# Reordering the phase-A trip body across ACT, DVE and PE: probability transposes, router steps and group-norm rounding moved earlier

A Trainium2 kernel in raw Bass, reviewed for correctness before it was run.

## The reference

~~~python
import numpy as np
import jax
import jax.numpy as jnp
def _softmax(x, axis=-1):
    return jax.nn.softmax(x, axis=axis)
def _gelu(x):
    return jax.nn.gelu(x, approximate=True)
def _silu(x):
    return jax.nn.silu(x)
def _sigmoid(x):
    return jax.nn.sigmoid(x)
def _layernorm(x, axis=-1, eps=1e-05):
    m = jnp.mean(x, axis=axis, keepdims=True)
    v = jnp.var(x, axis=axis, keepdims=True)
    return (x - m) / jnp.sqrt(v + eps)
def _scatter_add(tgt, idx, src, axis=0):
    return tgt.at[idx].add(src)
def _segment_sum(src, seg, n):
    return jax.ops.segment_sum(src, seg, n)
kernel_name = 'mk_early_fusion_d1_tok_img768_r4_2cabc1'
def setup_inputs(seed: int=0):
    np.random.seed(seed)
    _w = jnp.asarray
    def _rec_inputs():
        import jax
        import jax.numpy as jnp
        _rk = jax.random.key(seed)
        x = -0.000222058 + 0.999998 * jax.random.normal(jax.random.fold_in(_rk, 1), (8, 3, 96, 96), jnp.float32)
        txt = 0.00051943 + 0.577438 * jax.random.normal(jax.random.fold_in(_rk, 2), (8, 512, 192), jnp.float32)
        return (x, txt)
    x, txt = _rec_inputs()
    def _L0_tok_setup():
        import jax, jax.numpy as jnp
        import numpy as np
        PATCH = 16
        EMBED = 192
        key = jax.random.key(seed)
        k1, k2, k3 = jax.random.split(key, 3)
        B, C, H, W_ = (32, 3, 128, 128)
        patch_dim = C * PATCH * PATCH
        images = jax.random.normal(k1, (B, C, H, W_), dtype=jnp.float32)
        bound = 1.0 / np.sqrt(patch_dim)
        W = jax.random.uniform(k2, (EMBED, patch_dim), dtype=jnp.float32, minval=-bound, maxval=bound)
        b = jax.random.uniform(k3, (EMBED,), dtype=jnp.float32, minval=-bound, maxval=bound)
        return {'images': images, 'W': W, 'b': b}
    _L0_tok_all = _L0_tok_setup()
    _L0_tok_in = {k: v for k, v in _L0_tok_all.items() if k in ('W', 'b')}
    del _L0_tok_all
    def _L0_attn_setup():
        import jax, jax.numpy as jnp
        import numpy as np
        D_MODEL = 192
        NUM_HEADS = 3
        HEAD_DIM = D_MODEL // NUM_HEADS
        GN_EPS = 1e-05
        def _xavier(key, shape, gain=0.5):
            fan_in, fan_out = (shape[1], shape[0])
            a = gain * np.sqrt(6.0 / (fan_in + fan_out))
            return jax.random.uniform(key, shape, jnp.float32, -a, a)
        key = jax.random.key(seed)
        ks = jax.random.split(key, 5)
        x = jax.random.normal(ks[0], (4, 512, D_MODEL), jnp.float32)
        Wq = _xavier(ks[1], (D_MODEL, D_MODEL))
        Wk = _xavier(ks[2], (D_MODEL, D_MODEL))
        Wv = _xavier(ks[3], (D_MODEL, D_MODEL))
        Wo = _xavier(ks[4], (D_MODEL, D_MODEL))
        gammas = jnp.array([0.9, 0.95, 0.99], jnp.float32)
        gn_weight = jnp.ones((D_MODEL,), jnp.float32)
        gn_bias = jnp.zeros((D_MODEL,), jnp.float32)
        return {'x': x, 'Wq': Wq, 'Wk': Wk, 'Wv': Wv, 'Wo': Wo, 'gammas': gammas, 'gn_weight': gn_weight, 'gn_bias': gn_bias}
    _L0_attn_all = _L0_attn_setup()
    _L0_attn_in = {k: v for k, v in _L0_attn_all.items() if k in ('Wq', 'Wk', 'Wv', 'Wo', 'gammas', 'gn_weight', 'gn_bias')}
    del _L0_attn_all
    def _L0_ffn_setup():
        import jax, jax.numpy as jnp
        import numpy as np
        N_EMBD = 192
        EXPERT_SIZES = [(8, 128), (8, 256)]
        TOP_K = 8
        NORM_TOPK_PROB = True
        EXPERT_WIDTHS = []
        for cnt, w in EXPERT_SIZES:
            EXPERT_WIDTHS += [w] * cnt
        EXPERT_OFFSETS = np.concatenate([[0], np.cumsum(EXPERT_WIDTHS)]).astype(np.int64)
        NUM_EXPERTS = len(EXPERT_WIDTHS)
        TOTAL_WIDTH = int(EXPERT_OFFSETS[-1])
        key = jax.random.key(seed)
        k1, k2, k3, k4 = jax.random.split(key, 4)
        x = jax.random.normal(k1, (1, 512, N_EMBD), dtype=jnp.float32)
        router_w = jax.random.normal(k2, (NUM_EXPERTS, N_EMBD), dtype=jnp.float32) * 0.02
        w1 = jnp.clip(jax.random.normal(k3, (N_EMBD, TOTAL_WIDTH), dtype=jnp.float32) * 0.02, -0.06, 0.06)
        w2 = jnp.clip(jax.random.normal(k4, (TOTAL_WIDTH, N_EMBD), dtype=jnp.float32) * 0.02, -0.06, 0.06)
        return {'x': x, 'router_w': router_w, 'w1': w1, 'w2': w2}
    _L0_ffn_all = _L0_ffn_setup()
    _L0_ffn_in = {k: v for k, v in _L0_ffn_all.items() if k in ('router_w', 'w1', 'w2')}
    del _L0_ffn_all
    return {'x': x, 'txt': txt, 'L0_tok_W': _L0_tok_in['W'], 'L0_tok_b': _L0_tok_in['b'], 'L0_attn_Wq': _L0_attn_in['Wq'], 'L0_attn_Wk': _L0_attn_in['Wk'], 'L0_attn_Wv': _L0_attn_in['Wv'], 'L0_attn_Wo': _L0_attn_in['Wo'], 'L0_attn_gammas': _L0_attn_in['gammas'], 'L0_attn_gn_weight': _L0_attn_in['gn_weight'], 'L0_attn_gn_bias': _L0_attn_in['gn_bias'], 'L0_ffn_router_w': _L0_ffn_in['router_w'], 'L0_ffn_w1': _L0_ffn_in['w1'], 'L0_ffn_w2': _L0_ffn_in['w2']}
def reference(x, txt, L0_tok_W, L0_tok_b, L0_attn_Wq, L0_attn_Wk, L0_attn_Wv, L0_attn_Wo, L0_attn_gammas, L0_attn_gn_weight, L0_attn_gn_bias, L0_ffn_router_w, L0_ffn_w1, L0_ffn_w2):
    import jax
    import jax.numpy as jnp
    def _L0_tok_ref(images, W, b):
        import jax, jax.numpy as jnp
        import numpy as np
        PATCH = 16
        EMBED = 192
        B, C, H, Wd = images.shape
        nh, nw = (H // PATCH, Wd // PATCH)
        p = images.reshape(B, C, nh, PATCH, nw, PATCH)
        p = p.transpose(0, 2, 4, 1, 3, 5).reshape(B, nh * nw, C * PATCH * PATCH)
        return jnp.einsum('bnd,ed->bne', p, W) + b
    def _L0_attn_ref(x, Wq, Wk, Wv, Wo, gammas, gn_weight, gn_bias):
        import jax, jax.numpy as jnp
        import numpy as np
        D_MODEL = 192
        NUM_HEADS = 3
        HEAD_DIM = D_MODEL // NUM_HEADS
        GN_EPS = 1e-05
        def _xavier(key, shape, gain=0.5):
            fan_in, fan_out = (shape[1], shape[0])
            a = gain * np.sqrt(6.0 / (fan_in + fan_out))
            return jax.random.uniform(key, shape, jnp.float32, -a, a)
        B, L, D = x.shape
        H = gammas.shape[0]
        hd = D // H
        q = (x @ Wq.T).reshape(B, L, H, hd)
        k = (x @ Wk.T).reshape(B, L, H, hd)
        v = (x @ Wv.T).reshape(B, L, H, hd)
        scores = jnp.einsum('blhe,bmhe->bhlm', q, k) / jnp.sqrt(jnp.float32(hd))
        pos = jnp.arange(L)
        diff = pos[None, :] - pos[:, None]
        mask = diff >= 0
        dclip = jnp.maximum(diff, 0).astype(jnp.float32)
        decay = jnp.where(mask, gammas[:, None, None] ** dclip, 0.0)
        scores = scores * decay[None]
        weights = jax.nn.softmax(scores, axis=-1)
        o = jnp.einsum('bhlm,bmhe->blhe', weights, v)
        mean = o.mean(axis=(1, 3), keepdims=True)
        var = o.var(axis=(1, 3), keepdims=True)
        o = (o - mean) / jnp.sqrt(var + GN_EPS)
        y = o.reshape(B, L, D) * gn_weight + gn_bias
        return y @ Wo.T
    def _L0_ffn_ref(x, router_w, w1, w2):
        import jax, jax.numpy as jnp
        import numpy as np
        N_EMBD = 192
        EXPERT_SIZES = [(8, 128), (8, 256)]
        TOP_K = 8
        NORM_TOPK_PROB = True
        EXPERT_WIDTHS = []
        for cnt, w in EXPERT_SIZES:
            EXPERT_WIDTHS += [w] * cnt
        EXPERT_OFFSETS = np.concatenate([[0], np.cumsum(EXPERT_WIDTHS)]).astype(np.int64)
        NUM_EXPERTS = len(EXPERT_WIDTHS)
        TOTAL_WIDTH = int(EXPERT_OFFSETS[-1])
        B, S, D = x.shape
        xt = x.reshape(-1, D)
        T = xt.shape[0]
        logits = jnp.einsum('td,ed->te', xt, router_w)
        probs = jax.nn.softmax(logits, axis=-1)
        topk_w, topk_idx = jax.lax.top_k(probs, TOP_K)
        if NORM_TOPK_PROB:
            topk_w = topk_w / jnp.sum(topk_w, axis=-1, keepdims=True)
        comb = jnp.zeros((T, NUM_EXPERTS), dtype=xt.dtype)
        comb = comb.at[jnp.arange(T)[:, None], topk_idx].add(topk_w)
        out = jnp.zeros_like(xt)
        for e in range(NUM_EXPERTS):
            off = int(EXPERT_OFFSETS[e])
            wd = EXPERT_WIDTHS[e]
            h = jax.nn.gelu(xt @ w1[:, off:off + wd])
            out = out + comb[:, e:e + 1] * (h @ w2[off:off + wd, :])
        return out.reshape(B, S, D)
    h = _L0_tok_ref(x, L0_tok_W, L0_tok_b)
    h = jnp.concatenate([h, txt], axis=1)
    h = h + _L0_attn_ref(_layernorm(h, axis=-1), L0_attn_Wq, L0_attn_Wk, L0_attn_Wv, L0_attn_Wo, L0_attn_gammas, L0_attn_gn_weight, L0_attn_gn_bias)
    h = h + _L0_ffn_ref(_layernorm(h, axis=-1), L0_ffn_router_w, L0_ffn_w1, L0_ffn_w2)
    return h
_drawn_inputs = setup_inputs
def setup_inputs(seed=0):
    import zlib
    import numpy as np
    out = dict(_drawn_inputs(seed))
    spreads = {'L0_attn_gn_weight': (1.0, 0.2), 'L0_attn_gn_bias': (0.0, 0.1)}
    factors = {'L0_ffn_router_w': 4.151, 'L0_ffn_w1': 2.967, 'L0_ffn_w2': 2.931}
    for name, (base, spread) in spreads.items():
        noise = np.random.default_rng([zlib.crc32(name.encode()), seed]).standard_normal(out[name].shape)
        drawn = base * np.exp(spread * noise) if base else spread * noise
        out[name] = jnp.asarray(drawn.astype(out[name].dtype))
    for name, factor in factors.items():
        out[name] = (out[name] * factor).astype(out[name].dtype)
    return out
~~~

## The kernel before

This version passed the check below.

Parts that the change does not touch are left out, as marked.

~~~python
from contextlib import ExitStack
import concourse.bass as bass
from concourse import mybir
F32 = mybir.dt.float32
F32R = mybir.dt.float32r
ALU = mybir.AluOpType
ACT = mybir.ActivationFunctionType
AX = mybir.AxisListType
P = 128
B = 8
D = 192
IMG = 36
TXT = 512
L = IMG + TXT
NT = -(-L // P)
LAST = L - (NT - 1) * P
HALF = L // 2
H = 3
HD = D // H
KT = 6
EPS = 1e-5
NEG = -3.0e38
SUMS = 64
KEY_LAST = SUMS + NT - 1
LX = (NT - 1) * P + KEY_LAST
WIDTH = [LX - I * P for I in range(NT)]
OFF = [sum(WIDTH[:I]) for I in range(NT)]
PW = sum(WIDTH)
E = 16
EW = [128] * 8 + [256] * 8
TILE_E = [e for e in range(E) for _ in range(EW[e] // P)]
NW = len(TILE_E)
LAST_OF = [max(k for k in range(NW) if TILE_E[k] == e) for e in range(E)]
TOPK = 8
W1_SHARE = NW * P // B
W2_PART = NW // 4
CREDIT = 1
QK_W, V_W, O_W, R_W = 512, 256, D, E
AW = QK_W + V_W + O_W + R_W
DECAY_L = 127 + L + 1
def rows(I):
    return P if I < NT - 1 else LAST
def nth(b, per, k):
    return b * per + k
def early_fusion(nc, patches, txt, tok_w, tok_b, gammas, gn_w, gn_b, attn_w, w1, w2, out):
    ctx = ExitStack()
    phase_a, staging = ExitStack(), ExitStack()
    def sb(name, shape, dt=F32, scope=ctx):
        return scope.enter_context(nc.sbuf_tensor(name, shape, dt))
    def sem(name):
        return ctx.enter_context(nc.semaphore(name))
    with ctx:
        h = sb("h", [P, B, NT, D])
        ident = sb("ident", [P, P])
        ps = ctx.enter_context(nc.psum_tensor("ps", [P, 8, 512], F32))
        psf = ps[:, :, :].rearrange("p b n -> p (b n)")
        def sg(name, shape, dt=F32):
            return sb(name, shape, dt, staging)
        aw_raw = sg("aw_raw", [P, 2, AW])
        pat, tokw = sg("pat", [P, KT, B * IMG]), sg("tokw", [P, KT, D])
# ... lines 61 to 69 left out
        def sa(name, shape, dt=F32):
            return sb(name, shape, dt, phase_a)
        decay = sa("decay", [P, H, L])
        xn = sa("xn", [P, NT, 256])
# ... lines 74 to 87 left out
        xn2 = sa("xn2", [P, NT, 256])
        ot = sa("ot", [P, 2, L])
        y01_hi, y01_lo, y2 = sa("y01_hi", [P, L], F32R), sa("y01_lo", [P, L], F32R), sa("y2", [P, L], F32R)
        x2 = sa("x2", [P, 3, L], F32R)
        lt = sa("lt", [E, NT * P])
# ... lines 93 to 105 left out
        gvar, grstd = sa("gvar", [P, 2]), sa("grstd", [P, 2])
        gscale, gshift, gtmp = sa("gscale", [P, 2]), sa("gshift", [P, 2]), sa("gtmp", [P, 2])
        gsub = sa("gsub", [P, 2])
        lmax, lsub, lexp = sa("lmax", [P, NT]), sa("lsub", [P, NT, E]), sa("lexp", [P, NT, E])
# ... lines 110 to 124 left out
        decay_rows = nc.dram_tensor("decay_rows", [H, P * DECAY_L], F32).ap()
        x2_dram = nc.dram_tensor("x2_dram", [B, P, 3 * L], F32).ap()
        comb_dram = nc.dram_tensor("comb_dram", [B, E, L], F32).ap()
# ... lines 128 to 136 left out
        qk_done, qk_hi, qk_lo = sem("qk_done"), sem("qk_hi"), sem("qk_lo")
        v_done, v_copied = sem("v_done"), sem("v_copied")
        s_done, decayed, nm_ready = sem("s_done"), sem("decayed"), sem("nm_ready")
        exp_done, den_ready, probs_ready = sem("exp_done"), sem("den_ready"), sem("probs_ready")
# ... lines 141 to 143 left out
        gn_part, gn_sum, gn_var, gn_rstd = sem("gn_part"), sem("gn_sum"), sem("gn_var"), sem("gn_rstd")
        y_coeff, y_hi, y_lo = sem("y_coeff"), sem("y_hi"), sem("y_lo")
        wo_done, wo_added, ln2_var, xn2_ready = sem("wo_done"), sem("wo_added"), sem("ln2_var"), sem("xn2_ready")
        x2t_done, x2_hi, x2_lo, x2_stored = sem("x2t_done"), sem("x2_hi"), sem("x2_lo"), sem("x2_stored")
# ... lines 148 to 169 left out
        def tokens(ap, b, I):
            return ap[:rows(I), bass.ds(b, 1), I, :].rearrange("p a d -> p (a d)")
        @block.sync
        def _(sp):
# ... lines 174 to 262 left out
        def _(pool):
# ... lines 264 to 304 left out
            def gn_coefficients(t):
                pool.wait_ge(gn_var, nth(t, 1, 1))
                pool.tensor_tensor(grstd[:, :], gvar[:, :], neg_half[:, 0:2], ALU.pow)
                pool.drain()
                pool.tensor_tensor(gscale[:, :], grstd[:, :], gnw[:, :], ALU.mult)
                pool.drain()
                pool.tensor_tensor(gsub[:, :], gtot[:, :, 0], gscale[:, :], ALU.mult)
                pool.drain()
                pool.tensor_tensor(gshift[:, :], gnb[:, :], gsub[:, :], ALU.subtract).then_inc(y_coeff, 1)
            def second_norm(u):
                rstd_of(u, ln2_var, rstdb, mvb, vepsb, nmrb, ln2_rstd)
# ... lines 316 to 342 left out
        def _(sc_eng):
            a = sc_eng
            def copy(dst, src):
                return a.activation(dst, src, ACT.Copy)
            a.wait_ge(ld_aw, 16)
            copy(aw_hi[:, :, :], aw_raw[:, :, :]).then_inc(aw_hi_ready, 1)
            a.wait_ge(emb_done, 1)
            a.activation(emb[:, 0, :], ps[:, 0, 0:B * IMG], ACT.Identity, bias=tokb[:, 0:1])
            a.activation(emb[0:HD, 1, :], ps[0:HD, 1, 0:B * IMG], ACT.Identity, bias=tokb[0:HD, 1:2]).then_inc(emb_copied, 1)
            def norm_apply(b, rs, nmean, rs_ready, dst, normed):
                a.wait_ge(rs_ready, nth(b, 1, 1))
                for I in range(NT):
                    r = rows(I)
                    last = a.activation(dst[:r, I, 0:D], tokens(h, b, I), ACT.Identity, bias=nmean[:r, I:I + 1],
                                        scale=rs[:r, I:I + 1])
                last.then_inc(normed, 1)
            def x_hi(b):
# ... lines 360 to 363 left out
            def halves(bank):
                return ps[:, bank:bank + 2, 0:HALF]
            def two(ap):
                return ap.rearrange("p (a n) -> p a n", a=2)
            def scale_probs(b):
                a.wait_ge(den_ready, nth(b, 1, 1))
                for I in range(2):
                    t = pr[0][:, OFF[I]:OFF[I] + WIDTH[I]]
                    last = a.activation(t, t, ACT.Copy, scale=inv_den[0][:, I:I + 1])
                last.then_inc(probs_scaled, 1)
            def qk_round(b, tiles):
                for i, (dst, bank) in enumerate(((q01_hi, 6), (k01_hi, 4), (q2, 0), (k2_hi, 2))):
# ... lines 376 to 378 left out
                    copy(two(dst[:, :]), halves(bank)).then_inc(qk_hi, 1)
            def v_copy(b, parts):
                for i, (bank, t0, n) in enumerate(((5, 0, 2), (4, 2, 2), (3, 4, 1))):
                    if i not in parts:
                        continue
                    r = P if n == 2 else KEY_LAST
                    a.wait_ge(v_done, nth(b, 3, i + 1))
                    src = ps[:r, bank, 0:256 * n].rearrange("p (t d) -> p t d", t=n)
                    copy(v[:r, t0:t0 + n, 0:HD], src[:, :, 0:HD])
                    copy(v[:r, t0:t0 + n, P + HD:3 * P], src[:, :, HD:256]).then_inc(v_copied, 1)
            def exps(b, hh, tiles=range(NT)):
                s = hh % 2
                if hh == 0 and not (isinstance(b, int) and b == 0):
                    a.wait_ge(pt_done, nth(b - 1, 4 * H, 4 * H))
                for I in tiles:
                    if I == 0:
                        a.wait_ge(nm_ready, nth(b, 2 * H, 2 * hh + 1))
                    elif I == 1:
                        a.wait_ge(nm_ready, nth(b, 2 * H, 2 * hh + 2))
                        a.activation(zero_score[s][:, :], nm[s][:, :], ACT.Exp)
                    r = rows(I)
                    cols = slice(OFF[I], OFF[I] + WIDTH[I])
                    last = a.activation(pr[s][:r, cols], sc[s][:r, cols], ACT.Exp, bias=nm[s][:r, I:I + 1],
                                        accum_out=row_sum[s][:r, I:I + 1])
                    if I == NT - 1:
                        last.then_inc(exp_done, 1)
            def pt_copy(b, hh, groups=(0, 1, 2, 3)):
                for g in groups:
                    a.wait_ge(pt_done, nth(b, 4 * H, 4 * hh + g + 1))
                    if g == 0:
                        last = copy(pt[:KEY_LAST, 0, :], ps[:KEY_LAST, 5, :])
                    elif g == 1:
                        copy(pt[:KEY_LAST, 1, 0:LAST], ps[:KEY_LAST, 4, 0:LAST])
                        last = copy(pt[:, 1, 64:64 + 3 * P], ps[:, 4, 64:64 + 3 * P])
                    elif g == 2:
                        last = copy(pt[:, 2, :], ps[:, 5, :])
                    else:
                        last = copy(pt[:, 3, 0:3 * P], ps[:, 4, 0:3 * P])
                    last.then_inc(pt_copied, 1)
            def o_copy(b, i):
                a.wait_ge(o_done, nth(b, 2, i + 1))
                if i == 0 and not (isinstance(b, int) and b == 0):
                    a.wait_ge(y_lo, nth(b - 1, 2, 1))
                tail = 64 * i
                copy(ot[:, i, 0:512], ps[:, 6, :])
                copy(ot[:, i, 512:L], ps[:, 7, tail:tail + LAST]).then_inc(o_copied, 1)
            def y_round(t, parts=(0, 1)):
                if 0 in parts:
                    a.wait_ge(y_coeff, nth(t, 1, 1))
                for i in parts:
                    dst = (y01_hi, y2)[i]
                    a.activation(dst[:, :], ot[:, i, :], ACT.Identity, bias=gshift[:, i:i + 1], scale=gscale[:, i:i + 1])
                    a.activation(ot[:, i, :], ot[:, i, :], ACT.Identity, bias=gshift[:, i:i + 1],
                                 scale=gscale[:, i:i + 1]).then_inc(y_hi, 1)
            def x2_round(t, bank):
                a.wait_ge(x2t_done, nth(t, 3, 1))
                a.wait_ge(x2_stored, CREDIT + 16 * t)
                copy(x2[:, 0, 512:L], ps[:, bank, X2_AT:X2_AT + LAST])
                copy(x2[:, 2, 512:L], ps[:, bank, X2_AT + 64:X2_AT + 64 + LAST]).then_inc(x2_hi, 1)
                a.wait_ge(x2t_done, nth(t, 3, 2))
                copy(x2[:, 0, 0:512], ps[:, 6, :]).then_inc(x2_hi, 1)
                a.wait_ge(x2t_done, nth(t, 3, 3))
                copy(x2[:, 2, 0:512], ps[:, 7, :]).then_inc(x2_hi, 1)
            def logits_copy(t):
                a.wait_ge(lg_done, nth(t, 1, 1))
                copy(lt[:, 0:L].rearrange("p (a n) -> p a n", a=2), ps[0:E, 6:8, 0:HALF]).then_inc(lt_copied, 1)
            def logits_exp(t):
                a.wait_ge(l_sub, nth(t, 1, 1))
                a.activation(lexp[:, :, :], lsub[:, :, :], ACT.Exp).then_inc(l_exp, 1)
            def comb_copy(t, bank):
                a.wait_ge(ct_done, nth(t, 1, 1))
                a.wait_ge(ct_stored, CREDIT + 16 * t)
                copy(ct[:, 0:512], ps[0:E, bank, :])
                copy(ct[:, 512:NT * P], ps[0:E, bank + 1, 0:P]).then_inc(ct_copied, 1)
            def body(b, tail, router, more):
                t, u = b - 1, b - 2
                qk_round(b, (0,))
                if tail:
                    scale_probs(t)
                qk_round(b, (1, 2, 3))
                if tail:
                    pt_copy(t, 2)
                if router:
                    norm_apply(u, rstdb, nmrb, ln2_rstd, xn2, ln2_normed)
                exps(b, 0, (0,))
                if tail:
                    o_copy(t, 1)
                exps(b, 0, (1, 2, 3, 4))
                if router:
                    x2_round(u, 1)
                exps(b, 1, (0,))
                v_copy(b, (0,))
                exps(b, 1, (1,))
                v_copy(b, (1,))
                exps(b, 1, (2,))
                v_copy(b, (2,))
                exps(b, 1, (3, 4))
                if router:
                    logits_copy(u)
                pt_copy(b, 0)
                if router:
                    logits_exp(u)
                if more:
                    norm_apply(b + 1, rstd, nmr, ln1_rstd, xn, ln1_normed)
                pt_copy(b, 1, (0, 1))
                if tail:
                    y_round(t, (0,))
                pt_copy(b, 1, (2, 3))
                if tail:
                    y_round(t, (1,))
                exps(b, 2, (0,))
                o_copy(b, 0)
                if not more:
                    exps(b, 2, (1, 2, 3, 4))
                if router:
                    comb_copy(u, 4 if more else 0)
                if more:
                    x_hi(b + 1)
                if more:
                    exps(b, 2, (1, 2, 3, 4))
            def drain(t, u):
                scale_probs(t)
                pt_copy(t, 2)
                o_copy(t, 1)
                y_round(t)
                norm_apply(u, rstdb, nmrb, ln2_rstd, xn2, ln2_normed)
                x2_round(u, 4)
                norm_apply(t, rstdb, nmrb, ln2_rstd, xn2, ln2_normed)
                logits_copy(u)
                logits_exp(u)
                x2_round(t, 4)
                logits_copy(t)
                comb_copy(u, 0)
                logits_exp(t)
                comb_copy(t, 4)
            for s in (x2_stored, ct_stored, ct_copied):
                a.sem_inc(s, CREDIT)
            norm_apply(0, rstd, nmr, ln1_rstd, xn, ln1_normed)
            x_hi(0)
            iterations(a, body)
            drain(B - 1, B - 2)
            end_of_phase_a(a)
            copy(w2_hi[:, 0:W2_PART, :], w2_first[:, :, 0:P])
            copy(w2_r[:, 0:W2_PART, :], w2_first[:, :, P:256]).then_inc(w2_hi_ready, 1)
            def gelu(b, k):
                a.wait_ge(up_done, nth(b, NW, k + 1))
                if k >= 3 or not isinstance(b, int) or b:
                    a.wait_ge(act_lo_ready, nth(b, NW, k - 2))
                a.activation(act[k % 3][:, :, :], ps[:, 2 * (k % 2):2 * (k % 2) + 2, 0:HALF],
                             ACT.Gelu_apprx_tanh).then_inc(gelu_done, 1)
            def act_round(b, k):
                a.wait_ge(gated, nth(b, NW, k + 1))
                if k >= 3 or not isinstance(b, int) or b:
                    a.wait_ge(down_done, nth(b, NW, k - 2))
                copy(act_hi[k % 3][:, :, :], act[k % 3][:, :, :]).then_inc(act_hi_ready, 1)
            def ffn(b, more):
                gelu(b, 2)
                for k in range(2, NW - 1):
                    gelu(b, k + 1)
                    act_round(b, k)
                if more:
                    gelu(b + 1, 0)
                act_round(b, NW - 1)
                if more:
                    act_round(b + 1, 0)
# ... lines 544 to 557 left out
        def _(dve):
# ... lines 559 to 589 left out
            def image_tokens(i):
                return dve.tensor_copy(h[0:IMG, 2 * i:2 * i + 2, 0, :],
                                       ps[0:IMG, 2 + i, 0:2 * D].rearrange("p (b d) -> p b d", b=2))
            dve.wait_ge(ld_h0, 16 * NT)
# ... lines 594 to 604 left out
            for I in range(NT):
                dve.memset(lower_count[:, I:I + 1], float((P - 1) * I))
            def score_padding():
                for t in (0, 1):
                    dve.memset(sc[t][:, :], NEG)
# ... lines 610 to 614 left out
            def sub(dst, src, hi):
                return dve.tensor_tensor(dst, src, hi, ALU.subtract)
            def halves(bank, p0=0):
                return ps[p0:P, bank:bank + 2, 0:HALF]
            def two(ap):
                return ap.rearrange("p (a n) -> p a n", a=2)
            def x_ext(b):
                for i, bank in enumerate((0, 2)):
# ... lines 623 to 640 left out
            def apply_decay(b, hh):
                s = hh % 2
                for I in range(NT):
# ... lines 644 to 652 left out
                    else:
                        src = ps[:r, 3, S_AT[I]:S_AT[I] + n]
                    dve.tensor_tensor_reduce(out=dst, in0=src, in1=tab, scale=1.0 / 8, scalar=0.0 if I else NEG,
                                             op0=ALU.mult, op1=ALU.max,
                                             accum_out=mx[s][:r, I:I + 1]).then_inc(decayed, 1)
                    if I in (0, NT - 1):
                        dve.drain()
                        cols = slice(0, 1) if I == 0 else slice(1, NT)
                        dve.tensor_scalar(nm[s][:, cols], mx[s][:, cols], -1.0, None, ALU.mult).then_inc(nm_ready, 1)
            def normalise(b, hh):
                s = hh % 2
                dve.wait_ge(exp_done, nth(b, H, hh + 1))
# ... lines 665 to 676 left out
            def gn_partial(t):
                dve.wait_ge(o_copied, nth(t, 2, 2))
                for i in range(2):
                    for j in range(2):
                        dve.bn_stats(gst[:, i, 6 * j:6 * j + 6], ot[:, i, j * HALF:(j + 1) * HALF])
                dve.drain()
                for i in range(2):
# ... lines 684 to 697 left out
            def y_rest(t):
                for i, (p0, lo, hi) in enumerate(((0, y01_lo, y01_hi), (HD, y2, y2))):
                    dve.wait_ge(y_hi, nth(t, 2, i + 1))
                    sub(lo[p0:P, :], ot[p0:P, i, :], hi[p0:P, :]).then_inc(y_lo, 1)
            def add_attention(t, banks, parts=(0, 1, 2)):
                for i in parts:
                    bank, t0, n = banks[i], 2 * i, (2, 2, 1)[i]
                    r = P if n == 2 else LAST
# ... lines 706 to 721 left out
            def wide(ap, n):
                return ap.unsqueeze(2).broadcast_to([P, NT, n])
            def router_shift(t):
                dve.wait_ge(lgn_done, nth(t, 1, 1))
                logits = ps[:, 2, LG_AT:LG_AT + NT * E].rearrange("p (t e) -> p t e", t=NT)
                dve.tensor_reduce(lmax[:, :], logits, AX.X, ALU.max)
                dve.drain()
                dve.tensor_tensor(lsub[:, :, :], logits, wide(lmax[:, :], E), ALU.subtract).then_inc(l_sub, 1)
            def router_choose(t):
                dve.wait_ge(l_exp, nth(t, 1, 1))
                apart(dve, "dve")
                for I in range(NT):
                    dve.max(top[:, I, :], lexp[:, I, :])
                dve.drain()
                for I in range(NT):
                    dve.match_replace(left[:, I, :], top[:, I, :], lexp[:, I, :], -1.0)
                dve.tensor_reduce(tsum[:, :], top[:, :, :], AX.X, ALU.add)
                dve.drain()
                dve.reciprocal(tinv[:, :], tsum[:, :])
                dve.tensor_scalar(left[:, :, :], left[:, :, :], 0.0, None, ALU.is_lt)
                dve.drain()
                dve.tensor_tensor(chosen[:, :, :], left[:, :, :], lexp[:, :, :], ALU.mult)
                dve.drain()
                dve.tensor_tensor(comb[:, :, :], chosen[:, :, :], wide(tinv[:, :], E), ALU.mult).then_inc(comb_ready, 1)
            def body(b, tail, router, more):
                t, u = b - 1, b - 2
                if isinstance(b, int) and b == 0:
                    dve.wait_ge(ld_h, 16 * NT)
                qk_rest(b, (0,))
                if router:
                    norm_parts(u, st6b, (0, 1))
                qk_rest(b, (1,))
                if router:
                    norm_parts(u, st6b, (2, 3, 4))
                qk_rest(b, (2, 3))
                if router:
                    dve.drain()
                    norm_join(st6b, mvb, vepsb, ln2_var)
                if isinstance(b, int) and b == 0:
                    dve.wait_ge(ld_decay, 16)
                apply_decay(b, 0)
                if more:
                    norm_stats(b + 1, st6, mv, veps, ln1_var)
                apply_decay(b, 1)
                if router:
                    x2_rest(u, 1)
                normalise(b, 0)
                if tail:
                    gn_partial(t)
                normalise(b, 1)
                if tail:
                    gn_variance(t)
                if router:
                    router_shift(u)
                apply_decay(b, 2)
                if router:
                    router_choose(u)
                if tail:
                    y_rest(t)
                if more:
                    x_ext(b + 1)
                    if tail:
                        add_attention(t, (6, 7, 4), (0,))
                    x_lo(b + 1, (0,))
                    if tail:
                        add_attention(t, (6, 7, 4), (1,))
                    x_lo(b + 1, (1,))
                    if tail:
                        add_attention(t, (6, 7, 4), (2,))
                normalise(b, 2)
                if not more:
                    add_attention(t, (6, 7, 3))
            def drain(t, u):
                gn_partial(t)
                gn_variance(t)
                norm_stats(u, st6b, mvb, vepsb, ln2_var)
                y_rest(t)
                add_attention(t, (0, 1, 3))
                dve.wait_ge(ln2_rstd, nth(u, 1, 1))
                norm_stats(t, st6b, mvb, vepsb, ln2_var)
                x2_rest(u, 4)
                router_shift(u)
                x2_rest(t, 4)
                router_choose(u)
                router_shift(t)
                router_choose(t)
            x_ext(0)
            x_lo(0)
            score_padding()
            iterations(dve, body)
            drain(B - 1, B - 2)
            end_of_phase_a(dve)
            dve.wait_ge(w2_hi_ready, 1)
            sub(w2_lo[:, 0:W2_PART, :], w2_first[:, :, 0:P], w2_hi[:, 0:W2_PART, :])
            sub(w2_r[:, 0:W2_PART, HD:P], w2_first[:, :, P + HD:256], w2_r[:, 0:W2_PART, HD:P]).then_inc(w2_lo_ready, 1)
            def weigh(b, k):
                e = TILE_E[k]
                dve.wait_ge(gelu_done, nth(b, NW, k + 1))
                dve.wait_ge(ld_gate[e % 4], 16 * (b * (E // 4) + e // 4 + 1))
                dve.tensor_tensor(act[k % 3][:, :, :], act[k % 3][:, :, :], gate[e % 4][:, :, :],
                                  ALU.mult).then_inc(gated, 1)
            def act_rest(b, k):
                dve.wait_ge(act_hi_ready, nth(b, NW, k + 1))
                sub(act_lo[k % 3][:, :, :], act[k % 3][:, :, :], act_hi[k % 3][:, :, :]).then_inc(act_lo_ready, 1)
            def ffn(b, more):
                weigh(b, 2)
                for k in range(2, NW - 1):
                    weigh(b, k + 1)
                    act_rest(b, k)
                if more:
                    weigh(b + 1, 0)
                act_rest(b, NW - 1)
                if more:
                    act_rest(b + 1, 0)
                dve.wait_ge(down_done, nth(b, NW, NW))
                dve.tensor_copy(out_r[:, :].rearrange("p (a n) -> p a n", a=2), ps[:, 6:8, 0:HALF]).then_inc(acc_r_copied, 1)
                if more:
                    weigh(b + 1, 1)
                dve.wait_ge(outt_done, nth(b, 1, 1))
                groups = []
                for r, t0, n, bank in ((P, 0, NT - 1, 4), (LAST, NT - 1, 1, 5)):
                    hb = h[:r, bass.ds(b, 1), t0:t0 + n, :].rearrange("p a t d -> p (a t) d")
                    main = ps[:r, bank, 0:P * n].rearrange("p (t d) -> p t d", t=n)
                    rest = ps[:r, bank + 2, 0:P * n].rearrange("p (t d) -> p t d", t=n)
                    groups.append((hb, rest, out_t[:r, t0:t0 + n, :]))
                    last = dve.tensor_tensor(hb[:, :, 0:P], main, hb[:, :, 0:P], ALU.add)
                last.then_inc(out_ready, 1)
                for hb, rest, part in groups:
                    dve.tensor_tensor(part, rest[:, :, HD:P], hb[:, :, P:D], ALU.add)
# ... lines 851 to 865 left out
        def _(pe):
            def mm(dst, w, x, start, stop):
                return pe.matmul(dst, w, x, start=start, stop=stop)
            def series(dst, pairs):
                for i, (w, x) in enumerate(pairs):
                    last = mm(dst, w, x, i == 0, i == len(pairs) - 1)
                return last
            for k in range(KT):
                if k == 0:
# ... lines 875 to 888 left out
            def weights(c0, c1):
                return aw_hi[:, 0, c0:c1], aw_lo[:, 0, c0:c1], aw_hi[:, 1, c0:c1], aw_lo[:, 1, c0:c1]
            def x_transpose(b):
                pe.wait_ge(xn_ready, nth(b, 1, 1))
# ... lines 893 to 933 left out
            def scores(b, hh, tail, router):
# ... lines 935 to 940 left out
                for I in range(NT):
                    if hh == 0 and I < 2:
                        pe.wait_ge(qk_lo, nth(b, 4, 3 + I))
                    elif hh and I in (0, 1, 2):
# ... lines 945 to 950 left out
                        if hh == 2 and I == 2:
                            pe.wait_ge(v_copied, nth(b, 3, 3))
                    r, n = rows(I), L - P * I
                    q = slice(I * P, I * P + r)
                    if I == 0:
                        parts = [(ps[:, 0, 0:HALF], 0, HALF), (ps[:, 1, 0:HALF], HALF, L)]
                    elif I == 1:
                        parts = [(ps[:, 2, 0:n], P, L)]
                    else:
                        parts = [(ps[:r, 3, S_AT[I]:S_AT[I] + n], I * P, L)]
                    for dst, m0, m1 in parts:
                        last = series(dst, [(a_[g, q], b_[g, m0:m1]) for a_, b_ in pairs])
                    if I in (0, 1, 4):
# ... lines 964 to 969 left out
            def project(t, last_free, banks):
                ah, al, bh, bl = weights(QK_W + V_W, QK_W + V_W + O_W)
                pe.wait_ge(y_lo, nth(t, 2, 2))
                for I in range(NT):
# ... lines 974 to 978 left out
                    last = series(ps[:r, bank, at:at + D],
                                  [(y01_hi[:, c], ah), (y01_hi[:, c], al), (y01_lo[:, c], ah), (y2[:, c], bh), (y2[:, c], bl)])
                    if I in (1, 3, 4):
                        last.then_inc(wo_done, 1)
            def probs_transpose(b, hh, groups=(0, 1, 2, 3)):
                s = hh % 2
                def tile(dst, I, J):
                    n = P if J < NT - 1 else KEY_LAST
                    r, at = rows(I), OFF[I] + (J - I) * P
                    return pe.transpose(dst, pr[s][:r, at:at + n], ident[:r, :r])
                for g in groups:
                    if g == 0:
# ... lines 991 to 1034 left out
            def logits(u):
                ah, al, bh, bl = weights(QK_W + V_W + O_W, AW)
                pe.wait_ge(x2_lo, nth(u, 3, 3))
                for n, bank in ((0, 6), (1, 7)):
                    c = slice(n * HALF, (n + 1) * HALF)
                    last = series(ps[0:E, bank, 0:HALF],
                                  [(ah, x2[:, 0, c]), (al, x2[:, 0, c]), (ah, x2[:, 1, c]), (bh, x2[:, 2, c]), (bl, x2[:, 2, c])])
                last.then_inc(lg_done, 1)
            def logits_transpose(u, head):
                pe.wait_ge(lt_copied, nth(u, 1, 1))
                if head:
                    pe.wait_ge(decayed, nth(u + 2, NT * H, NT + 2))
                apart(pe, "pe")
                for I in range(NT):
                    at = LG_AT + I * E
                    last = pe.transpose(ps[:, 2, at:at + E], lt[:, I * P:(I + 1) * P], ident[0:E, 0:E])
                last.then_inc(lgn_done, 1)
            def comb_transpose(u, first):
                pe.wait_ge(comb_ready, nth(u, 1, 1))
                for I in range(NT):
                    bank, at = (first, I * P) if I < NT - 1 else (first + 1, 0)
                    last = pe.transpose(ps[0:E, bank, at:at + P], comb[:, I, :], ident[:, :])
                last.then_inc(ct_done, 1)
            def body(b, tail, router, more):
                t, u = b - 1, b - 2
                qk(b, tail, router)
                if tail:
                    pe.wait_ge(qk_lo, nth(b, 4, 2))
                    probs_transpose(t, 2, (0, 1))
                scores(b, 0, tail, router)
                if tail:
                    probs_transpose(t, 2, (2, 3))
                    pe.wait_ge(qk_lo, nth(b, 4, 1))
                    attend(t, 2)
                scores(b, 1, tail, router)
                if router:
                    pe.wait_ge(o_copied, nth(t, 2, 2))
                    pe.wait_ge(decayed, nth(b, NT * H, NT + 1))
                    x2_transpose(u, 1)
                values(b, tail)
                if router:
                    logits(u)
                pe.wait_ge(v_copied, nth(b, 3, 3))
                probs_transpose(b, 0, (0, 1))
                if router:
                    logits_transpose(u, True)
                if tail:
                    gn_sums(t, True)
                probs_transpose(b, 0, (2, 3))
                if tail and not router:
                    pe.wait_ge(o_copied, nth(t, 2, 2))
                attend(b, 0)
                pe.wait_ge(pt_copied, nth(b, 4 * H, 4))
                probs_transpose(b, 1, (0, 1))
                scores(b, 2, tail, router)
                probs_transpose(b, 1, (2, 3))
                attend(b, 1)
                if more:
                    x_transpose(b + 1)
                if router:
                    comb_transpose(u, 4 if more else 0)
                if tail and more:
                    pe.wait_ge(o_copied, nth(b, 2, 1))
                    project(t, (ct_copied, CREDIT + nth(u, 1, 1)) if router else None, (6, 7, 4))
            def drain(t, u):
                pe.wait_ge(o_copied, nth(t, 2, 1))
                project(u, None, (6, 7, 3))
                probs_transpose(t, 2)
                pe.wait_ge(wo_added, nth(u, 3, 3))
                attend(t, 2)
                gn_sums(t, False)
                pe.wait_ge(ct_copied, CREDIT + nth(u - 1, 1, 1))
                project(t, None, (0, 1, 3))
                pe.wait_ge(o_copied, nth(t, 2, 2))
                x2_transpose(u, 4)
                logits(u)
                pe.wait_ge(gn_var, nth(t, 1, 1))
                logits_transpose(u, False)
                x2_transpose(t, 4)
                logits(t)
                pe.wait_ge(wo_added, nth(t, 3, 3))
                comb_transpose(u, 0)
                pe.wait_ge(l_sub, nth(u, 1, 1))
                logits_transpose(t, False)
                comb_transpose(t, 4)
            x_transpose(0)
            iterations(pe, body)
            drain(B - 1, B - 2)
            end_of_phase_a(pe)
            pe.wait_ge(w1_split, B)
            def up(b, k, parts=(0, 1)):
                if k == 0 and 0 in parts:
                    pe.wait_ge(ld_x2, 16 * (b + 1))
                if k >= 2 or not isinstance(b, int) or b:
                    pe.wait_ge(gelu_done, nth(b, NW, k - 1))
                w = slice(k * P, (k + 1) * P)
                for n in parts:
                    def x(c):
                        return x2_all[:, bass.ds(b, 1), c, n * HALF:(n + 1) * HALF].rearrange("p a n -> p (a n)")
                    last = series(ps[:, 2 * (k % 2) + n, 0:HALF],
                                  [(w1_hi[:, 0, w], x(0)), (w1_lo[:, 0, w], x(0)), (w1_hi[:, 0, w], x(1)),
                                   (w1_hi[:, 1, w], x(2)), (w1_lo[:, 1, w], x(2))])
                if 1 in parts:
                    last.then_inc(up_done, 1)
            def down(b, k):
# ... lines 1140 to 1184 left out
LG_AT = L - P
GN_AT = LG_AT + NT * E
X2_AT = 320
S_AT = {2: 0, 3: L - 2 * P, 4: (L - 2 * P) + (L - 3 * P)}
def _stack(np, wt):
    return np.ascontiguousarray(np.stack([wt[0:128], np.concatenate([wt[128:192], wt[128:192]])], axis=1))
def kernel(x, txt, L0_tok_W, L0_tok_b, L0_attn_Wq, L0_attn_Wk, L0_attn_Wv, L0_attn_Wo, L0_attn_gammas,
           L0_attn_gn_weight, L0_attn_gn_bias, L0_ffn_router_w, L0_ffn_w1, L0_ffn_w2):
# ... lines 1193 to 1201 left out
    def columns(vec):
        return np.stack([vec[0:128], np.concatenate([vec[128:192], vec[128:192]])], axis=1)
    arrays = {
        "patches": img.transpose(1, 0, 2),
# ... lines 1206 to 1217 left out
    args = [nc.dram_tensor(n, a.shape, F32, kind="ExternalInput").ap() for n, a in arrays.items()]
    out = nc.dram_tensor("out", (B, L, D), F32, kind="ExternalOutput").ap()
    early_fusion(nc, *args, out)
    r = run_bass_kernel_spmd(nc, [arrays], core_ids=[0])
    return r.results[0]["out"]
~~~

## The change

The change shortens the critical path of each attention trip by interleaving independent work more tightly. PE starts head 0's probability transposes as soon as banks 5 and 4 are free, and ACT copies the first two groups out before it finishes head 1's exponentials. DVE normalises head 0 before the router's residual work and runs the router's shift and selection ahead of head 2's decay. ACT splits the rounding of the normalised output into two steps so that each half fills a wait for transposes, and score padding moves ahead of the first wait on x.

~~~diff
--- before.py
+++ after.py
@@ -421,16 +421,16 @@
                     a.wait_ge(y_lo, nth(b - 1, 2, 1))
                 tail = 64 * i
                 copy(ot[:, i, 0:512], ps[:, 6, :])
                 copy(ot[:, i, 512:L], ps[:, 7, tail:tail + LAST]).then_inc(o_copied, 1)
-            def y_round(t, parts=(0, 1)):
-                if 0 in parts:
+            def y_of(dst, i):
+                return a.activation(dst, ot[:, i, :], ACT.Identity, bias=gshift[:, i:i + 1], scale=gscale[:, i:i + 1])
+            def y_round(t, i):
+                if i == 0:
                     a.wait_ge(y_coeff, nth(t, 1, 1))
-                for i in parts:
-                    dst = (y01_hi, y2)[i]
-                    a.activation(dst[:, :], ot[:, i, :], ACT.Identity, bias=gshift[:, i:i + 1], scale=gscale[:, i:i + 1])
-                    a.activation(ot[:, i, :], ot[:, i, :], ACT.Identity, bias=gshift[:, i:i + 1],
-                                 scale=gscale[:, i:i + 1]).then_inc(y_hi, 1)
+                y_of((y01_hi, y2)[i][:, :], i)
+            def y_whole(t, i):
+                y_of(ot[:, i, :], i).then_inc(y_hi, 1)
             def x2_round(t, bank):
                 a.wait_ge(x2t_done, nth(t, 3, 1))
                 a.wait_ge(x2_stored, CREDIT + 16 * t)
                 copy(x2[:, 0, 512:L], ps[:, bank, X2_AT:X2_AT + LAST])
@@ -471,22 +471,26 @@
                 exps(b, 1, (1,))
                 v_copy(b, (1,))
                 exps(b, 1, (2,))
                 v_copy(b, (2,))
+                pt_copy(b, 0, (0, 1))
                 exps(b, 1, (3, 4))
                 if router:
                     logits_copy(u)
-                pt_copy(b, 0)
+                pt_copy(b, 0, (2, 3))
                 if router:
                     logits_exp(u)
                 if more:
                     norm_apply(b + 1, rstd, nmr, ln1_rstd, xn, ln1_normed)
+                if tail:
+                    y_round(t, 0)
                 pt_copy(b, 1, (0, 1))
                 if tail:
-                    y_round(t, (0,))
+                    y_whole(t, 0)
+                    y_round(t, 1)
                 pt_copy(b, 1, (2, 3))
                 if tail:
-                    y_round(t, (1,))
+                    y_whole(t, 1)
                 exps(b, 2, (0,))
                 o_copy(b, 0)
                 if not more:
                     exps(b, 2, (1, 2, 3, 4))
@@ -499,9 +503,11 @@
             def drain(t, u):
                 scale_probs(t)
                 pt_copy(t, 2)
                 o_copy(t, 1)
-                y_round(t)
+                for i in range(2):
+                    y_round(t, i)
+                    y_whole(t, i)
                 norm_apply(u, rstdb, nmrb, ln2_rstd, xn2, ln2_normed)
                 x2_round(u, 4)
                 norm_apply(t, rstdb, nmrb, ln2_rstd, xn2, ln2_normed)
                 logits_copy(u)
@@ -762,21 +768,21 @@
                 apply_decay(b, 0)
                 if more:
                     norm_stats(b + 1, st6, mv, veps, ln1_var)
                 apply_decay(b, 1)
+                normalise(b, 0)
                 if router:
                     x2_rest(u, 1)
-                normalise(b, 0)
                 if tail:
                     gn_partial(t)
+                if router:
+                    router_shift(u)
                 normalise(b, 1)
                 if tail:
                     gn_variance(t)
                 if router:
-                    router_shift(u)
+                    router_choose(u)
                 apply_decay(b, 2)
-                if router:
-                    router_choose(u)
                 if tail:
                     y_rest(t)
                 if more:
                     x_ext(b + 1)
@@ -804,11 +810,11 @@
                 x2_rest(t, 4)
                 router_choose(u)
                 router_shift(t)
                 router_choose(t)
+            score_padding()
             x_ext(0)
             x_lo(0)
-            score_padding()
             iterations(dve, body)
             drain(B - 1, B - 2)
             end_of_phase_a(dve)
             dve.wait_ge(w2_hi_ready, 1)
@@ -1071,17 +1077,18 @@
                     pe.wait_ge(o_copied, nth(t, 2, 2))
                     pe.wait_ge(decayed, nth(b, NT * H, NT + 1))
                     x2_transpose(u, 1)
                 values(b, tail)
+                pe.wait_ge(v_copied, nth(b, 3, 2))
+                probs_transpose(b, 0, (0, 1))
                 if router:
                     logits(u)
-                pe.wait_ge(v_copied, nth(b, 3, 3))
-                probs_transpose(b, 0, (0, 1))
+                probs_transpose(b, 0, (2, 3))
                 if router:
                     logits_transpose(u, True)
                 if tail:
                     gn_sums(t, True)
-                probs_transpose(b, 0, (2, 3))
+                pe.wait_ge(v_copied, nth(b, 3, 3))
                 if tail and not router:
                     pe.wait_ge(o_copied, nth(t, 2, 2))
                 attend(b, 0)
                 pe.wait_ge(pt_copied, nth(b, 4 * H, 4))
~~~

## The check

The check is the build for the chip, then a run in the instruction-level simulator with its race detector on. The run must end, and the outputs must be finite and agree with the reference within bounds. The ways it can end:

A. it passes
B. a data race: two accesses to the same memory (SBUF, PSUM or DRAM) that nothing orders, a PSUM bank conflict among them
C. a semaphore race: a wait that different increments can meet, or an increment or clear that is not ordered with a wait and can change what the wait sees
D. deadlock or hang: instructions wait on each other for ever, whether the build finds the cycle, the simulator stops, or the run times out
E. NaN or inf turns up in an output or on the way
F. wrong values: finite, but they differ from the reference by more than the check allows
G. a read of memory that was never written or still holds another tile's data, or an access out of bounds
H. the build refuses the kernel: no space, an operand or instruction that the hardware rules do not allow, or a check of the builder such as low-precision accumulation
I. the chip stops the program with an error

## The review, before the run

**DVE router order against PSUM banks (least trusted).** Two implied orderings came from the old DVE order, so each consumer has to be rechecked.

*Banks 0 and 1, last trip (b = 7, `more` false).*
- `comb_transpose(u, 4 if more else 0)` writes `ps[0:E, 0, 0:512]` and `ps[0:E, 1, 0:128]`. Its only visible wait is `pe.wait_ge(comb_ready, nth(u, 1, 1))`.
- Head 2's row tile 0 scores lie in `ps[:, 0, 0:HALF]` and `ps[:, 1, 0:HALF]`, and DVE reads them in `apply_decay(b, 2)`.
- Before, `router_choose(u)` followed `apply_decay(b, 2)`, so `comb_ready` proved those reads finished. Now `router_choose(u)` comes first and proves nothing about them.
- Between `scores(b, 2)` and `comb_transpose`, PE runs only `probs_transpose(b, 1, (2, 3))` and `attend(b, 1)`. These depend on head 1's copies. On ACT, those copies precede `exps(b, 2, (0,))`, the first step that needs head 2's decay.
- `x_transpose(b + 1)` is skipped on this trip. No path from `decayed` for head 2 to the transposes is visible. Partitions 0–15 of the scores can be overwritten while DVE still has to read them.

*Bank 2, every trip with a router (from b = 2).*
- `LG_AT` = 548 − 128 = 420 and `GN_AT` = 420 + 80 = 500, so logits and group-norm sums evidently share bank 2. The `gn_var` wait before `logits_transpose(u, False)` in `drain` fits this.
- PE runs `logits_transpose(u, True)` and then `gn_sums(t, True)`.
- Before, `router_shift(u)` followed `gn_variance(t)`, which needs PE's sums, so PE had finished with the bank. Now `router_shift(u)` needs only `lgn_done` and reads columns 420–499 while `gn_sums` may write from column 500.
- `gn_sums` is hidden, but it cannot wait on `l_sub`: the old order would then have deadlocked.
- The Trainium skill's PSUM page says two engines in one bank and quadrant collide even at disjoint columns. The code respects that elsewhere: `x2_transpose(u, 1)` writes from column 320 yet waits for the decay reads of columns 0–273.
- `l_sub` also no longer implies that `gn_variance` has read bank 2. Whether `scores(b, 2)` waits for `gn_var` separately is hidden.

**PE wait lowered to `nth(b, 3, 2)`.** Safe. `v_copy` parts 0 and 1 read banks 5 and 4, exactly the banks of transpose groups 0 and 1. Part 2 reads bank 3, and `scores(b, 2)` waits for all three at `I == 2`. `attend(b, 0)` still waits for three before reading `v`.

**Deadlock.** No cycle found.
- `normalise(b, 0)` needs ACT's head 0 exponentials, which are earlier in ACT's order.
- `pt_copy(b, 0, (0, 1))` needs PE's transposes, which need only `probs_ready` and two v copies.
- `logits` needs `x2_rest`, which now follows `normalise(b, 0)`.
- `router_shift` needs `logits_copy`, which follows `exps(b, 1, (3, 4))` with nothing pending on DVE.
- `logits_exp` needs `l_sub`, produced before `normalise(b, 1)`.
- `y_round(t, 0)` needs `gn_var`, then Pool. DVE reaches it without head 2.

**Counts.** Still four `pt_copied` per head in group order, and two `y_hi`, three `v_copied`, 15 `decayed` and one `comb_ready` per trip. Each visible increment keeps its engine and its order.

**y buffers.** `y_whole(t, i)` follows `y_round(t, i)` on ACT, so the count covers both writes. `y01_hi` and `y2` are rewritten after `pt_done` of trip b, and PE reaches that after `project` of the previous trip. `ot[:, 0]` is still protected by the `y_lo` wait in `o_copy`.

**SBUF reuse.** `sc[0]`, `mx[0]` and `nm[0]` are rewritten for head 2 after `normalise(b, 0)` has waited for `exp_done`. `pr[0]` is rewritten after head 1's `pt_done`. `pt` slots are overwritten only after PE has passed the previous `attend`.

**Padding move.** DVE's own program order still puts it before the first `apply_decay`. No visible reader is affected.

**Numerics, shapes, build.** Operands and formulas are unchanged. Wrong values could come only from the bank overwrite, which the detector should report first.

Chances: A 6%, B 87%, C 1%, D 2%, E 0.5%, F 2%, G 0.5%, H 0.5%, I 0.5%.

Forecast: B

## The result

The version failed with a data race.

~~~text
PsumBankConflict: PSUM bank conflict (core 0): DVE READ(ps) and the earlier PE WRITE(ps) both use PSUM bank 2, partitions 0-31, and nothing orders them: the earlier instruction is PE instruction #578 and engine DVE is only synchronized with PE instructions through #577. Two engines may not access one 2048-byte PSUM bank within the same 32-partition quadrant at the same time, reads included and whether or not their bytes overlap (here partitions 0-127 on PE and 0-127 on DVE): the bank is one single-ported RAM per partition and the hardware does not arbitrate. On trn2 the NEFF runs to completion and NRT reports TRAINIUM_NC_ERROR_TYPE_PSUM_COLLISION (NRT_EXEC_COMPLETED_WITH_ERR, code 1004), a colliding read can return corrupted data and a colliding Activation or DVE write is mostly dropped; measured for every pairing of a PE write, an Activation read or write and a DVE read or write in one block, clean across quadrants and across banks. Order the two with a semaphore wait, or put them on different banks. (neuron-cc's scheduler fences such pairs, in a pass concourse does not run; Tile serializes the accesses to each PSUM bank.)
Prior Instruction I-3960 :  PE Matmult wait:S[gn_part]>=R[PE_PE_iterations_fori_3685_i_snap_3688] out=[dt.float32@ps_set+1524:[[4096, 128], [1, 4]]] in=[dt.float32@gmv_set:[[4, 128], [1, 4]], dt.float32@head_mean_set:[[128, 128], [1, 128]]] start_tensor_calc=True stop_tensor_calc=True tile_size=(128, 128) tile_position=(0, 0)  update:S[gn_sum]++1
Current Instruction I-2257 : DVE TensorReduce wait:S[lgn_done]>=R[DVE_tmp_2238] out=[dt.float32@lmax_set:[[5, 128], [1, 5]]] in=[dt.float32@ps_set+1444:[[4096, 128], [16, 5], [1, 16]]] op=AluOpType.max axis=AxisListType.X 
~~~

## The repair

A later version passed the same check. Against the failing version:

~~~diff
--- before.py
+++ after.py
@@ -471,22 +471,22 @@
                 exps(b, 1, (1,))
                 v_copy(b, (1,))
                 exps(b, 1, (2,))
                 v_copy(b, (2,))
                 pt_copy(b, 0, (0, 1))
                 exps(b, 1, (3, 4))
                 if router:
                     logits_copy(u)
                 pt_copy(b, 0, (2, 3))
+                if more:
+                    norm_apply(b + 1, rstd, nmr, ln1_rstd, xn, ln1_normed)
                 if router:
                     logits_exp(u)
-                if more:
-                    norm_apply(b + 1, rstd, nmr, ln1_rstd, xn, ln1_normed)
                 if tail:
                     y_round(t, 0)
                 pt_copy(b, 1, (0, 1))
                 if tail:
                     y_whole(t, 0)
                     y_round(t, 1)
                 pt_copy(b, 1, (2, 3))
                 if tail:
                     y_whole(t, 1)
@@ -768,24 +768,23 @@
                 apply_decay(b, 0)
                 if more:
                     norm_stats(b + 1, st6, mv, veps, ln1_var)
                 apply_decay(b, 1)
                 normalise(b, 0)
                 if router:
                     x2_rest(u, 1)
                 if tail:
                     gn_partial(t)
-                if router:
-                    router_shift(u)
                 normalise(b, 1)
                 if tail:
                     gn_variance(t)
                 if router:
+                    router_shift(u)
                     router_choose(u)
                 apply_decay(b, 2)
                 if tail:
                     y_rest(t)
                 if more:
                     x_ext(b + 1)
                     if tail:
                         add_attention(t, (6, 7, 4), (0,))
                     x_lo(b + 1, (0,))
@@ -1092,18 +1091,20 @@
                     pe.wait_ge(o_copied, nth(t, 2, 2))
                 attend(b, 0)
                 pe.wait_ge(pt_copied, nth(b, 4 * H, 4))
                 probs_transpose(b, 1, (0, 1))
                 scores(b, 2, tail, router)
                 probs_transpose(b, 1, (2, 3))
                 attend(b, 1)
                 if more:
                     x_transpose(b + 1)
+                if not more:
+                    pe.wait_ge(decayed, nth(b, NT * H, NT * H))
                 if router:
                     comb_transpose(u, 4 if more else 0)
                 if tail and more:
                     pe.wait_ge(o_copied, nth(b, 2, 1))
                     project(t, (ct_copied, CREDIT + nth(u, 1, 1)) if router else None, (6, 7, 4))
             def drain(t, u):
                 pe.wait_ge(o_copied, nth(t, 2, 1))
                 project(u, None, (6, 7, 3))
                 probs_transpose(t, 2)
~~~

## Which parts matter

Each of these was run through the same check:

- the repair without its part at lines 480 to 483 (from `if router:`) of the failing version: passed the check
- only the part of the repair at lines 777 to 778 (from `if router:`) of the failing version: deadlocked ("DeadlockException: Deadlock detected! / simulate(): machine quiescent with 6 timeline(s) still parked — deadlock: /   core 0 I-2279: parked on SemWait { wait: SyncWait { sync_type: semaphore, id: 162, ant_name: Some("l_exp"), wait_mode: sem_ge_reg, wait_value: None, wait_reg: Some("DVE_tmp_2238") }, receive_overhead_ns: 11 }")
- the repair without its part at lines 783 to 783 (from `router_choose(u)`) of the failing version: deadlocked ("DeadlockException: Deadlock detected! / simulate(): machine quiescent with 9 timeline(s) still parked — deadlock: /   core 0 I-2279: parked on SemWait { wait: SyncWait { sync_type: semaphore, id: 162, ant_name: Some("l_exp"), wait_mode: sem_ge_reg, wait_value: None, wait_reg: Some("DVE_tmp_2238") }, receive_overhead_ns: 11 }")
- the repair without its part at lines 1101 to 1101 (from `if router:`) of the failing version: failed with a data race ("PsumBankConflict: PSUM bank conflict (core 0): PE WRITE(ps) and the earlier DVE READ(ps) both use PSUM bank 0, partitions 0-31, and nothing orders them: the earlier instruction is DVE instruction #983 and engine PE is only synchronized with DVE instructions through #982. Two engines may not access one 2048-byte PSUM bank within the same 32-partition quadrant at the same time, reads included and whether or not their bytes overlap (here partitions 0-127 on DVE and 0-15 on PE): the bank is one single-ported RAM per partition and the hardware does not arbitr")
- only the part of the repair at lines 480 to 483 (from `if router:`) of the failing version: failed with a data race, as before
- only the part of the repair at lines 783 to 783 (from `router_choose(u)`) of the failing version: failed with a data race, as before

## Why

**The reported fault.** Bank 2 holds two things side by side. `LG_AT = L - P` is 548 − 128 = 420, and `GN_AT = LG_AT + NT * E` is 420 + 80 = 500. The message's offsets match. DVE's `ps_set+1444` is 1024 + 420, the logits that `router_shift` reduces, 80 columns. PE's `ps_set+1524` is 1024 + 500, a four-column matmul with `update:S[gn_sum]++1`, so it belongs to `gn_sums`.

In the PE body, `logits_transpose(u, True)` comes first and `gn_sums(t, True)` follows. `router_shift` waits only for `dve.wait_ge(lgn_done, nth(t, 1, 1))`, which the last logits transpose raises. That wait therefore covers the transposes and not the matmul after them. The tool says the same: "engine DVE is only synchronized with PE instructions through #577", while the matmul is #578.

Before the change, `router_shift(u)` stood after `gn_variance(t)` on DVE. The change put it before `normalise(b, 1)` and `gn_variance(t)`, so the DVE read and the PE write became unordered. The body of `gn_variance` is not printed. That it waits for `gn_sum` is inferred from the matmul's update and from the old order passing.

**A second fault behind it.** The change also moved `router_choose(u)` ahead of `apply_decay(b, 2)`. On the trip without `more`, `comb_transpose(u, 4 if more else 0)` writes banks 0 and 1. These also hold head 2's scores for row tile 0. The old order let `comb_ready` prove that DVE had read them, and the new order does not. The run of the repair without its part at line 1101 reports this: "PE WRITE(ps) and the earlier DVE READ(ps) both use PSUM bank 0", with partitions 0-15 on PE.

**What the repair does.**
- Deleting the early `router_shift(u)` (lines 777 to 778) and calling it after `gn_variance(t)` (line 783) are two halves of one move. This restores a real order between the `gn_sums` write and the logits read.
- `pe.wait_ge(decayed, nth(b, NT * H, NT * H))` under `if not more:` (line 1101) makes PE wait for all 15 decay steps of the trip before `comb_transpose` writes banks 0 and 1. By the printed code, in which part of `apply_decay` is left out, step 11, head 2's row tile 0, looks enough (not run).
- The swap of `norm_apply` and `logits_exp` on ACT (lines 480 to 483) has nothing to do with the faults. The repair passes without it, and alone it leaves the race as before.

The repair without the swap passed, and that is exactly the move plus the wait. Both are cures: they order the accesses instead of hiding them.

**The deadlocks among the partial runs.** With only the deletion, or with the whole repair except the insertion at line 783, no `router_shift` is left in the body. On ACT, `logits_exp` waits for `l_sub`. The only other `router_shift` calls are in the DVE `drain`, after the loop. On DVE, `router_choose` then waits for `l_exp`, which `logits_exp` would raise, and it stands before that `drain`. DVE cannot reach the call that would free ACT, and it parks on `l_exp` as the tool prints. These runs show only that half a move is not a repair.

Inserting the late call while keeping the early one leaves the race, since the early read is still unordered.

**Not settled.** The message does not name the trip of the first report, and both waits compare against registers. Whether the move without the wait but also without the ACT swap would show the bank 0 conflict was not run.

## On a chip

Yes, it could do harm: the Trainium skill's page "PSUM — Partial Sum Buffer" reports that a TensorE write and a VectorE read in one bank and quadrant raise `PSUM_COLLISION` even at disjoint columns when they overlap in time, and that colliding reads mostly get wrong data. The bank 0 fault could also overwrite unread scores on partitions 0 to 15, since by the code both uses begin at column 0. Whether the instructions would really overlap in time on a chip is not shown.

## The review in hindsight

The review forecast B and named both faults. The deciding step was "Now `router_shift(u)` needs only `lgn_done` and reads columns 420–499 while `gn_sums` may write from column 500." It came from asking what the old DVE order had implied, and from computing `LG_AT` and `GN_AT`. The offsets 1444 and 1524 in the report confirm that arithmetic.

It also closed the escape that the hidden `gn_sums` might wait for `l_sub`, by noting that the old order would then have deadlocked.

The claim on banks 0 and 1 in the last trip is confirmed for bank 0 by the run of the repair without its new `decayed` wait. The review did not say which conflict would be reported first. It listed the last-trip one ahead of the one possible from b = 2, although by the code the latter can arise in earlier trips. The choice of letter does not depend on this.

## What to carry to other kernels

When a step moves earlier in one engine's program, list every ordering that its old place implied, for its own reads and for the semaphores it raises, and find a wait that still gives each one. Check PSUM by bank and quadrant, not by columns: a semaphore raised by one PE instruction says nothing about the next PE write into the same bank. Check the last trip separately where a bank choice depends on a flag such as `more`. After the first race is repaired, look for a second one opened by the same change.
